# A change to a kernel

A Trainium2 kernel in raw Bass. Each change is traced through the code before it is run; then its result is given, and at the end why.

## The inputs

From the reference program:

~~~python
kernel_name = 'mk_conv_preact_d2_conv_nhwc192_93ac73'
~~~

The reference program's inputs, by name, type and shape:

~~~text
x: float32 [32, 56, 56, 192]
L0_conv_qkv_weight: float32 [576, 192]
L0_conv_qkv_bias: float32 [576]
L0_conv_proj_weight: float32 [192, 192]
L0_conv_proj_bias: float32 [192]
L0_conv_rel_bias_table: float32 [169, 6]
L1_conv_Wv: float32 [192, 192]
L1_conv_Wa: float32 [192, 486]
L1_conv_ba: float32 [486]
L1_conv_Wp: float32 [192, 192]
L1_conv_bp: float32 [192]
~~~

## The kernel

This version passes the check below. Parts that the changes do not touch are left out, as marked.

~~~python
from contextlib import ExitStack
import numpy as np
import concourse.bass as bass
from concourse import mybir
F32 = mybir.dt.float32
ALU = mybir.AluOpType
ACT = mybir.ActivationFunctionType
AX = mybir.AxisListType
B, H, W, C = 32, 56, 56, 192
HEADS, HD = 6, 32
WIN, SHIFT = 7, 3
NTOK = WIN * WIN
NWIN = H // WIN
ROW = NWIN * NTOK
CH = 96
NC = C // CH
HC = HEADS // NC
GROUPS = 32
GC = C // GROUPS
GN_EPS = 1e-5
# ... lines 21 to 27 stand in the diff
HALF = HN // 2
SX = 32
IP = 32
RAS = 60
XT = 2 * HALF + 1
TC = K * XT
AH = HC * KK * KK
BN = 6
# ... lines 36 to 40 left out
def past(eng, sem, value):
    at(eng, sem, value + 1)
# ... lines 43 to 45 left out
class Stats:
    def __init__(self, sb, sem, tag, psum, gmat, x_row, passed):
# ... lines 48 to 57 left out
        self.mm = sem("stat_mm_" + tag)
        self.psum, self.gmat, self.x_row = psum, gmat, x_row
    def rows(self, dve, i, rows):
        for row in rows:
            for c in range(NC):
                out = self.bn[:, c, bass.ds(row, 1), :].rearrange("p a n -> p (a n)")
                dve.bn_stats(out, self.x_row(i, row, c)).then_inc(self.step, 1)
# ... lines 65 to 70 left out
    def mean_mm(self, pe, i):
        pe.wait_ge(self.step, i * STAT_STEPS + 18)
        pe.matmul(self.psum[:, 0:NC], self.gmat[:, :], self.mv[:, :, 0], start=True, stop=True) \
            .then_inc(self.mm, 1)
    def spread(self, dve, i):
        dve.wait_ge(self.mm, 2 * i + 1)
# ... lines 77 to 80 left out
        dve.tensor_tensor(self.dev[:, :], self.dev[:, :], self.dev[:, :], ALU.mult) \
            .then_inc(self.step, 1)
        dve.wait_ge(self.step, i * STAT_STEPS + 21)
        dve.tensor_tensor(self.dev[:, :], self.dev[:, :], self.mv[:, :, 1], ALU.add) \
            .then_inc(self.step, 1)
    def var_mm(self, pe, i):
        pe.wait_ge(self.step, i * STAT_STEPS + 22)
        pe.matmul(self.psum[:, 0:NC], self.gmat[:, :], self.dev[:, :], start=True, stop=True) \
            .then_inc(self.mm, 1)
    def variance(self, dve, i):
        dve.wait_ge(self.mm, 2 * i + 2)
        dve.tensor_scalar(self.var[:, :], self.psum[:, 0:NC], GN_EPS, None, ALU.add).then_inc(self.step, 1)
    def root(self, act, i):
        act.wait_ge(self.step, i * STAT_STEPS + 23)
        act.activation(self.std[:, :], self.var[:, :], ACT.Sqrt).then_inc(self.rooted, 1)
    def affine(self, dve, i):
        scale = self.norm[:, bass.ds(i % 2, 1), 0, :].rearrange("p a c -> p (a c)")
        bias = self.norm[:, bass.ds(i % 2, 1), 1, :].rearrange("p a c -> p (a c)")
        dve.wait_ge(self.rooted, i + 1)
        dve.reciprocal(scale, self.std[:, :]).then_inc(self.step, 1)
        dve.wait_ge(self.step, i * STAT_STEPS + 24)
        dve.scalar_tensor_tensor(out=bias, in0=self.gmean[:, :], scalar=-1.0, in1=scale,
# ... lines 103 to 109 stand in the diff
        def sem(name):
            return ctx.enter_context(nc.semaphore(name))
        bank = [ctx.enter_context(nc.psum_tensor(f"l0_bank{i}", [128, 512], F32)) for i in range(8)]
# ... lines 113 to 134 stand in the diff
        top = sb("top", [128, PAIRS * HEADS])
        total = sb("total", [128, PAIRS * HEADS])
        rtotal = sb("rtotal", [128, PAIRS * HEADS])
        pt = sb("pt", [128, 2, 3, 128])
        o = sb("o", [128, 2, 2, ROW])
        aggregate = sb("aggregate", [CH, NC, 2])
        bn1 = sb("bn1", [CH, NC, NWIN, BN])
        consts = sem("consts")
        zeroed = sem("zeroed")
        bias_ready = sem("bias_ready")
# ... lines 145 to 152 stand in the diff
        exp_ready, total_ready, rtotal_ready = sem("exp_ready"), sem("total_ready"), sem("rtotal_ready")
        prob_ready = sem("prob_ready")
        pt_raw, pt_ready = sem("pt_raw"), sem("pt_ready")
        pv_done = sem("pv_done")
# ... lines 157 to 163 stand in the diff
        def x_row(r, c):
            return x[:, bass.ds(r % (2 * NWIN), 1), c, :].rearrange("p a (w n) -> p (a w) n", n=NTOK)
        def act_norm(act, r, i, s):
            at(act, stats.step, (i + 1) * STAT_STEPS)
# ... lines 168 to 216 stand in the diff
                     VB[64 * w:64 * w + 64, 0:2 * C].rearrange("p (a h o d) -> p a h o d", a=2, h=3, o=2)
                     [:, :, :, odd, :]) for w in range(2) for odd in range(2)]
        def dve_v(dve, r, s):
            past(dve, pv_done, 4 * (r - 1))
            dve.wait_ge(v_raw, 2 * r + 1)
            for dst, values in v_pieces(s, 0):
                dve.tensor_copy(dst, values).then_inc(v_ready[0], 1)
        def act_v(act, r, s):
            past(act, pv_done, 4 * (r - 1))
            act.wait_ge(v_raw, 2 * r + 2)
# ... lines 227 to 243 stand in the diff
            at(dve, exp_ready, r)
# ... lines 245 to 251 stand in the diff
            return s4[:, 2 * half:2 * half + 2, :, 0:NTOK].rearrange("p a h m -> p (a h) m")
        def dve_centre(dve, r, half):
            first, n = half * 2 * HEADS, 2 * HEADS
            dve.wait_ge(s_biased, 2 * r + half + 1)
            dve.tensor_reduce(top[:, first:first + n], half_of(logit, half), AX.X, ALU.max) \
                .then_inc(top_ready, 1)
            dve.wait_ge(top_ready, 2 * r + half + 1)
            dve.tensor_tensor(half_of(logit, half), half_of(logit, half),
                              top[:, first:first + n].unsqueeze(2).broadcast_to([128, n, NTOK]),
                              ALU.subtract).then_inc(centred, 1)
        def act_exp(act, r, s):
            act.wait_ge(centred, 2 * (r + 1))
            past(act, pt_raw, 4 * (r - 1))
            act.activation(prob[:, s, :, :, 0:NTOK].rearrange("p a h m -> p (a h) m"),
                           logit[:, :, :, :].rearrange("p a h m -> p (a h) m"), ACT.Exp) \
                .then_inc(exp_ready, 1)
        def dve_total(dve, r, s):
            dve.wait_ge(exp_ready, r + 1)
            at(dve, prob_ready, r)
            dve.tensor_reduce(total[:, :], prob[:, s, :, :, 0:NTOK].rearrange("p a h m -> p (a h) m"),
                              AX.X, ALU.add).then_inc(total_ready, 1)
            dve.wait_ge(total_ready, r + 1)
            dve.reciprocal(rtotal[:, :], total[:, :]).then_inc(rtotal_ready, 1)
        def pool_scale(pool, r, s):
            pool.wait_ge(rtotal_ready, r + 1)
            pr = prob[:, s, :, :, 0:NTOK].rearrange("p a h m -> p (a h) m")
            pool.tensor_tensor(pr, pr, rtotal[:, :].unsqueeze(2).broadcast_to([128, PAIRS * HEADS, NTOK]),
                               ALU.mult).then_inc(prob_ready, 1)
        def pe_turn(pe, r, s, p):
            if p == 0:
                pe.wait_ge(prob_ready, r + 1)
            past(pe, pt_ready, 4 * r + max(p - 1, 0))
            for hp in range(3):
                mm = pe.transpose(PT[p % 2][:, hp * 128:(hp + 1) * 128],
                                  prob[:, s, p, 2 * hp:2 * hp + 2, :].rearrange("p h m -> p (h m)"),
                                  ident[:, :])
            mm.then_inc(pt_raw, 1)
        def pe_attend(pe, r, s, p):
            past(pe, pt_ready, 4 * r + p + 1)
            if p == 0:
                for half in range(2):
                    pe.wait_ge(v_ready[half], 4 * (r + 1))
            if p % 2 == 0:
                past(pe, o_ready, 2 * r + p // 2)
            for w in range(2):
                col = (2 * (p % 2) + w) * NTOK
                for hp in range(3):
                    rows = 64 * (hp % 2)
                    cols = col + (hp // 2) * (ROW // 2)
                    mm = pe.matmul(OB[rows:rows + 64, cols:cols + NTOK], vbd[:, s, 2 * p + w, hp, :],
                                   pt[:, p % 2, hp, 64 * w:64 * w + NTOK], start=True, stop=True)
            mm.then_inc(pv_done, 1)
        def act_turned(act, r, p):
            past(act, pt_raw, 4 * r + p + 1)
            past(act, pv_done, 4 * r + max(p - 1, 0))
            act.activation(pt[:, p % 2, :, :].rearrange("p h n -> p (h n)"), PT[p % 2][:, 0:384],
                           ACT.Copy).then_inc(pt_ready, 1)
# ... lines 309 to 324 stand in the diff
                          start=True, stop=False)
                pe.matmul(QK[c][0:CH, 0:ROW], wp_sb[0:64, 1, c * CH:(c + 1) * CH], o[0:64, s, 1, :],
                          start=False, stop=True).then_inc(proj_raw, 1)
        def dve_residual(dve, r):
            for c in range(NC):
                dve.wait_ge(proj_raw, 2 * r + c + 1)
                row = x[:, bass.ds(r % (2 * NWIN), 1), c, :].rearrange("p a n -> p (a n)")
                dve.scalar_tensor_tensor(out=row, in0=QK[c][0:CH, 0:ROW], scalar=bp[:, c:c + 1], in1=row,
                                         op0=ALU.add, op1=ALU.add).then_inc(res_done[c], 1)
        def dve_measure(dve, r, i, row):
            for c in range(NC):
                past(dve, res_done[c], r + 1)
            past(dve, summed_up, 3 * i)
# ... lines 338 to 341 left out
                    .then_inc(measured, 1)
        def dve_sum_up(dve, i):
            dve.wait_ge(measured, 2 * NWIN * (i + 1))
            dve.sem_inc(stats.passed, 1)
            for c in range(NC):
                dve.bn_aggr(aggregate[:, c, :], bn1[:, c, :, :].rearrange("p a b -> p (a b)"))                     .then_inc(summed_up, 1)
            past(dve, summed_up, 3 * i + 2)
            dve.tensor_copy(mv1[:, bass.ds(i, 1), :, :].rearrange("p a c n -> p (a c n)"),
# ... lines 350 to 357 stand in the diff
                pe_v(pe, r + 1, 1 - s, 0)
            if attend:
                pe_turn(pe, r, s, 0)
                pe_turn(pe, r, s, 1)
            if front:
                pe_logits(pe, r + 1, 1 - s, 0)
            if attend:
                if statistics is not None:
# ... lines 366 to 380 left out
        def dve_step(dve, r, s, attend=True, front=True, last_row=0, statistics=None):
            if front:
# ... lines 383 to 388 left out
                for half in range(2):
                    dve_bias(dve, r + 1, half, last_row)
                    dve_centre(dve, r + 1, half)
            if statistics is not None:
                stats.affine(dve, statistics)
            if attend:
                dve_residual(dve, r)
            if front:
                dve_total(dve, r + 1, 1 - s)
# ... lines 398 to 404 stand in the diff
                act_turned(act, r, 2)
                act_outputs(act, r, s, 0)
                act_turned(act, r, 3)
                act_outputs(act, r, s, 1)
            if statistics is not None:
                stats.root(act, statistics)
            if image is not None:
                act_norm(act, r + 2, image, s)
            if front:
                act_v(act, r + 1, 1 - s)
                act_exp(act, r + 1, 1 - s)
        block = ctx.enter_context(nc.Block())
# ... lines 417 to 423 stand in the diff
            def load(i, slot):
                sp.dma_start(x[:, slot * NWIN:(slot + 1) * NWIN, :, :].rearrange("p a c n -> p (a c n)"),
                             x_in[bass.ds(i, 1), :, :].rearrange("a p n -> (a p) n")).then_inc(x_loaded, 16)
            def store(i, slot):
                for c in range(NC):
                    past(sp, res_done[c], NWIN * (i + 1))
                sp.dma_start(x1[bass.ds(i, 1), :, :].rearrange("a p n -> (a p) n"),
                             x[:, slot * NWIN:(slot + 1) * NWIN, :, :].rearrange("p a c n -> p (a c n)")) \
# ... lines 432 to 436 left out
            with sp.Fori(0, B // 2 - 1) as pair:
                for slot in range(2):
                    store(2 * pair + slot, slot)
                    sp.wait_ge(x_loaded, 16 * (2 * pair + slot + 2))
                    sp.wait_ge(measured, 2 * NWIN * (2 * pair + slot + 1))
                    load(2 * pair + slot + 2, slot)
            for slot in range(2):
                store(B - 2 + slot, slot)
# ... lines 445 to 453 stand in the diff
                    pool_scale(pool, i * NWIN + 2 * p + 1, 1)
                    pool_scale(pool, i * NWIN + 2 * p + 2, 0)
                pool_scale(pool, i * NWIN + 7, 1)
                if not last:
                    pool_scale(pool, i * NWIN + 8, 0)
            with pool.Fori(0, B - 1) as i:
                image(i, False)
            image(B - 1, True)
# ... lines 462 to 476 stand in the diff
            stats.spread(dve, 0)
            stats.variance(dve, 0)
            stats.affine(dve, 0)
            dve_step(dve, -1, 1, attend=False)
            def image(i, last):
                def pair(j0, step_rows=0, last_pair=False):
                    for k in range(2):
                        dve_step(dve, i * NWIN + j0 + k, k, front=not (last and last_pair and k == 1),
# ... lines 485 to 487 left out
                        if step_rows is not None and not last:
                            dve.wait_ge(x_loaded, 16 * (i + 2))
                            first = step_rows + 2 * k
                            stats.rows(dve, i + 1, (first, first + 1))
                pair(0, None)
                with dve.Fori(1, 3) as p:
                    pair(2 * p, 4 * p - 4)
                if not last:
                    stats.aggregate(dve, i + 1)
                pair(6, None, True)
                dve_sum_up(dve, i)
            with dve.Fori(0, B - 1) as i:
                image(i, False)
# ... lines 501 to 508 stand in the diff
            act_step(act, -1, 1, attend=False, image=0)
            def image(i, last):
                def pair(j0, last_pair=False):
                    for k in range(2):
                        end = last and last_pair
                        act_step(act, i * NWIN + j0 + k, k, front=not (end and k == 1),
                                 image=None if end else i + 1 if last_pair else i,
                                 statistics=i + 1 if last_pair and k == 0 and not last else None)
                with act.Fori(0, 3) as p:
                    pair(2 * p)
                if not last:
                    act.wait_ge(x_loaded, 16 * (i + 2))
                pair(6, True)
            with act.Fori(0, B - 1) as i:
                image(i, False)
            image(B - 1, True)
# ... lines 525 to 531 stand in the diff
            def image(i, last):
                def pair(j0, last_pair=False):
                    for k in range(2):
                        pe_step(pe, i * NWIN + j0 + k, k, front=not (last and last_pair and k == 1),
                                statistics=i + 1 if last_pair and k == 0 and not last else None)
                with pe.Fori(0, 3) as p:
                    pair(2 * p)
                pair(6, True)
            with pe.Fori(0, B - 1) as i:
                image(i, False)
            image(B - 1, True)
def outlook_layer(nc, x1, mv, out, w_v, w_a, b_a, w_proj, b_proj, gmat_d):
    with ExitStack() as ctx:
        def sb(name, shape):
            return ctx.enter_context(nc.sbuf_tensor(name, shape, F32))
        def sem(name):
            return ctx.enter_context(nc.semaphore(name))
        bank = [ctx.enter_context(nc.psum_tensor(f"l1_bank{i}", [128, 512], F32)) for i in range(8)]
        OB, VB = bank[0:6], bank[6:8]
# ... lines 551 to 554 left out
        NH = NG * HC
# ... lines 556 to 558 left out
        SLOTS = 4
        TSLOTS = HC
        ZSLOTS = 2
        ops = NWIN // SLOTS
        rows = sb("rows", [CH, SLOTS, NC, ROW])
        wv = sb("wv", [CH, NC, C])
        wa = sb("wa", [CH, NC, 2 * AH])
        ba = sb("ba", [128, AH])
        wp_sb = sb("wp1", [CH, NC, C])
        bp = sb("bp1", [CH, NC])
        gmat = sb("gmat1", [CH, CH])
        norm = sb("norm1", [CH, 2, B, NC])
        xn = sb("xn1", [CH, 2, NC, 2, RAS, SX])
# ... lines 572 to 575 left out
        total = sb("total1", [128, HALF, HC * KK])
# ... lines 577 to 580 left out
        consts, zeroed, passed = sem("consts1"), sem("zeroed1"), sem("passed1")
# ... lines 582 to 593 left out
        o_raw, o_ready = sem("o1_raw"), sem("o1_ready")
        folded, y_ready = sem("folded"), sem("y_ready")
        proj_raw, res_done = sem("proj1_raw"), sem("res1_done")
# ... lines 597 to 603 left out
        def pe_norms(pe):
            pe.matmul(STATS_PSUM, gmat[:, :], flat(mv[:, :, :, 0]), start=True, stop=True).then_inc(normed, 1)
            pe.wait_ge(normed, 5)
            pe.matmul(STATS_PSUM, gmat[:, :], flat(mv[:, :, :, 0]), start=True, stop=True).then_inc(normed, 1)
            pe.wait_ge(normed, 7)
        def dve_norms(dve):
# ... lines 610 to 614 left out
            dve.tensor_tensor(flat(mv[:, :, :, 0]), flat(mv[:, :, :, 0]), flat(mv[:, :, :, 0]), ALU.mult) \
                .then_inc(normed, 1)
            dve.wait_ge(normed, 4)
            dve.tensor_tensor(flat(mv[:, :, :, 0]), flat(mv[:, :, :, 0]), flat(mv[:, :, :, 1]), ALU.add) \
                .then_inc(normed, 1)
            dve.wait_ge(normed, 6)
            dve.tensor_scalar(flat(mv[:, :, :, 0]), STATS_PSUM, GN_EPS, None, ALU.add).then_inc(normed, 1)
            scale, bias = flat(norm[:, 0, :, :]), flat(norm[:, 1, :, :])
            dve.wait_ge(normed, 8)
            dve.reciprocal(scale, flat(mv[:, :, :, 0])).then_inc(normed, 1)
            dve.wait_ge(normed, 9)
            dve.scalar_tensor_tensor(out=bias, in0=bias, scalar=-1.0, in1=scale,
                                     op0=ALU.mult, op1=ALU.mult).then_inc(normed, 1)
# ... lines 628 to 632 left out
        def norm_pieces(i, s, row):
            first = WIN * row + SHIFT + 1
            return [(xn[:, s, c, f, first:first + WIN, SHIFT + 1:SX].rearrange("p r (w n) -> p w r n", n=WIN),
                     rows[:, row % SLOTS, c, f * ROW // 2:(f + 1) * ROW // 2]
# ... lines 637 to 639 left out
        def dve_norm(dve, i, s, row):
            dve.wait_ge(x_loaded[row % SLOTS], 16 * (ops * i + row // SLOTS + 1))
            if row == 0:
                past(dve, v_raw, NG * NB * (i - 1))
            dve.sem_inc(passed, 1)
            for raster, x, scale, shift in norm_pieces(i, s, row):
                dve.tensor_scalar(raster, x, scale, shift, ALU.mult, ALU.add).then_inc(xn_raw, 1)
        def pool_wrap_xn(pool, i, s):
            pool.wait_ge(xn_raw, NORMS * NWIN * (i + 1))
            pool.sem_inc(passed, 1)
            for c in range(NC):
                pool.tensor_copy(xn[:, s, c, 0, SHIFT + 1:RAS, 1:SHIFT + 1],
                                 xn[:, s, c, 1, SHIFT + 1:RAS, SX - SHIFT:SX]).then_inc(xn_ready, 1)
                pool.tensor_copy(xn[:, s, c, 1, SHIFT + 1:RAS, 0:SHIFT + 1],
                                 xn[:, s, c, 0, SHIFT + 1:RAS, 2 * HALF:SX]).then_inc(xn_ready, 1)
            pool.wait_ge(xn_ready, 6 * i + 4)
            pool.sem_inc(passed, 1)
            for c in range(NC):
                pool.tensor_copy(xn[:, s, c, :, 1:SHIFT + 1, :], xn[:, s, c, :, H + 1:RAS, :]) \
                    .then_inc(xn_ready, 1)
        def dve_pool(dve, i, s, c):
            dve.wait_ge(xn_ready, 6 * (i + 1))
            for n in range(4 * c, 4 * c + 4):
# ... lines 663 to 665 left out
                dve.tensor_tensor(rowsum[:, :, :], xn[:, s, c, f, r0:r1:2, 1:2 * HALF + 1],
                                  xn[:, s, c, f, r0 + 1:r1 + 1:2, 1:2 * HALF + 1], ALU.add) \
# ... lines 668 to 670 left out
                dve.tensor_tensor(pooled[:, c, :, f, i0:i0 + HALF].rearrange("p j i -> p i j"),
                                  pair[:, :, :, 0], pair[:, :, :, 1], ALU.add).then_inc(pooled_ready, 1)
        def pe_logits(pe, i):
            pe.wait_ge(pooled_ready, POOLS * (i + 1))
            for jp in range(JP):
# ... lines 676 to 679 left out
                for j in range(2):
                    for kc in range(NC):
                        for hc in range(NC):
                            mm = pe.matmul(VB[(jp + 1) % 2][64 * hc:64 * hc + 64, j * AH:(j + 1) * AH],
                                           pooled[:, kc, 2 * jp + j, :, :].rearrange("p f i -> p (f i)"),
                                           wa[:, kc, hc * AH:(hc + 1) * AH], start=(kc == 0), stop=(kc == NC - 1))
                mm.then_inc(a_raw, 1)
# ... lines 687 to 690 left out
        def dve_logits(dve, i, jp):
# ... lines 692 to 694 left out
            dve.scalar_tensor_tensor(out=a[:, 2 * jp:2 * jp + 2, :],
                                     in0=VB[(jp + 1) % 2][:, 0:2 * AH].rearrange("p (j a) -> p j a", j=2),
                                     scalar=0.25, in1=ba[:, :].unsqueeze(1).broadcast_to([128, 2, AH]),
                                     op0=ALU.mult, op1=ALU.add).then_inc(a_biased, 1)
        def dve_top(dve, i, n):
            dve.wait_ge(a_biased, JP * i + PARTS[n].stop // 2)
            at(dve, a_scaled, HC * i)
            dve.tensor_reduce(of_part(n), part(n), AX.X, ALU.max).then_inc(top_ready, 1)
        def dve_centre(dve, i, n):
            dve.wait_ge(top_ready, 2 * i + n + 1)
            top = of_part(n).unsqueeze(2).broadcast_to([128, len(PARTS[n]) * HC * KK, KK])
            dve.tensor_tensor(part(n), part(n), top, ALU.subtract).then_inc(a_centred, 1)
        def act_exp(act, i, n):
            act.wait_ge(a_centred, 2 * i + n + 1)
            act.activation(part(n), part(n), ACT.Exp, scale=QSCALE).then_inc(a_exp, 1)
        def dve_total(dve, i, n):
            dve.wait_ge(a_exp, 2 * i + n + 1)
            dve.tensor_reduce(of_part(n), part(n), AX.X, ALU.add).then_inc(total_ready, 1)
# ... lines 713 to 725 left out
        def pool_scale(pool, i, h):
            pool.wait_ge(rtotal_ready, 2 * (i + 1))
            head = a[:, :, h * PP:(h + 1) * PP].rearrange("P j (p q) -> P j p q", q=KK)
            pool.tensor_tensor(head, head, total[:, :, h * KK:(h + 1) * KK].unsqueeze(3)
                               .broadcast_to([128, HALF, KK, KK]), ALU.mult).then_inc(a_scaled, 1)
# ... lines 731 to 733 left out
            pool.wait_ge(a_scaled, HC * i + h + 1)
            pool.tensor_tensor(left, left, right, ALU.add).then_inc(a_ready, 1)
        def act_spread(act, i, hs):
            g, h = hs // HC, hs % HC
            act.wait_ge(a_ready, HC * i + h + 1)
            at(act, t_ready, NH * i + hs + 1 - ZSLOTS)
            for p0, p1 in ((0, 2 * K), (2 * K, KK)):
                if p0:
                    act.wait_ge(z_begun, K * (NH * i + hs + 1))
                for qy in range(K):
# ... lines 744 to 748 left out
                    act.activation(diagonal, src, ACT.Copy).then_inc(z_ready if p0 else z_begun, 1)
        def dve_turn(dve, i, hs):
            dve.wait_ge(z_ready, K * (NH * i + hs + 1))
            past(dve, o_raw, NB * (NG * i + hs // HC))
            dve.transpose(t[:, hs % TSLOTS, :], z[:, hs % ZSLOTS, :]).then_inc(t_ready, 1)
        def pe_values(pe, i, g, s):
            c, f = g // 2, g % 2
            for kb in range(NB):
# ... lines 757 to 759 left out
                for k, row in enumerate(bank_rows[kb]):
                    for kc in range(NC):
                        mm = pe.matmul(VB[kb % 2][0:CH, k * CH:(k + 1) * CH],
                                       xn[:, s, kc, f, 2 * row:2 * row + K, :].rearrange("p r x -> p (r x)"),
                                       wv[:, kc, c * CH:(c + 1) * CH], start=(kc == 0), stop=(kc == NC - 1))
                mm.then_inc(v_raw, 1)
        def act_values(act, i, g, kb):
            past(act, v_raw, NB * (NG * i + g) + kb + 1)
            r = bank_rows[kb]
            act.activation(v[:, r.start:r.stop, :].rearrange("p i d -> p (i d)"),
                           VB[kb % 2][0:CH, 0:len(r) * CH], ACT.Copy).then_inc(v_ready, 1)
        def pe_heads(pe, i, g):
            pe.wait_ge(t_ready, NH * i + HC * (g + 1))
            if g == 0:
                past(pe, res_done, 2 * NWIN * i)
            for kb in range(NB):
                pe.wait_ge(v_ready, NB * (NG * i + g) + kb + 1)
                if g > 0:
                    pe.wait_ge(o_ready, NB * (NG * i + g - 1) + kb + 1)
                for k, row in enumerate(bank_rows[kb]):
                    for h in range(HC):
                        turned = t[:, (HC * g + h) % TSLOTS, :].rearrange("p (n i) -> p n i", i=IP)
                        mm = pe.matmul(OB[kb][32 * h:32 * h + 32, k * TC:(k + 1) * TC],
                                       v[:, row, HD * h:HD * (h + 1)], turned[:, :, row],
                                       start=True, stop=True)
                mm.then_inc(o_raw, 1)
        def act_outputs(act, i, g, kb):
            past(act, o_raw, NB * (NG * i + g) + kb + 1)
            past(act, folded, FOLDS * i + FOLDED[g])
            r = bank_rows[kb]
            act.activation(o[:, r.start:r.stop, :].rearrange("p i n -> p (i n)"),
                           OB[kb][0:CH, 0:len(r) * TC], ACT.Copy).then_inc(o_ready, 1)
        def pool_fold(pool, i, g):
            c, f = g // 2, g % 2
            pool.wait_ge(o_ready, NB * (NG * i + g + 1))
            if g == 0:
                past(pool, proj_raw, 2 * NWIN * i)
# ... lines 797 to 802 left out
            for n, (py, x0, x1_, add) in enumerate(steps):
# ... lines 804 to 807 left out
                if add:
                    past(pool, folded, FOLDS * i + FOLDED[g] + n)
                    pool.tensor_tensor(dst, dst, src, ALU.add).then_inc(folded, 1)
                else:
                    pool.tensor_copy(dst, src).then_inc(folded, 1)
        def pool_wrap_y(pool, i):
            past(pool, folded, FOLDS * (i + 1))
# ... lines 815 to 821 left out
        def proj_bank(row, c):
            return OB[2 * (row % 3) + c][0:CH, 0:ROW]
        def pe_proj(pe, i):
            pe.wait_ge(y_ready, 4 * (i + 1))
            for row in range(NWIN):
                if row >= 3:
                    past(pe, res_done, 2 * (NWIN * i + row - 2))
                first = WIN * row + SHIFT + 1
                for c in range(NC):
                    for kc in range(NC):
                        mm = pe.matmul(proj_bank(row, c), wp_sb[:, kc, c * CH:(c + 1) * CH],
                                       y[:, kc, first:first + WIN, SHIFT + 1:RAS]
                                       .rearrange("p r (w n) -> p w r n", n=WIN),
                                       start=(kc == 0), stop=(kc == NC - 1))
                    mm.then_inc(proj_raw, 1)
        def dve_residual(dve, i, row):
            dve.wait_ge(res_loaded[row % SLOTS], 16 * (ops * i + row // SLOTS + 1))
            for c in range(NC):
                past(dve, proj_raw, 2 * (NWIN * i + row) + c + 1)
                r = rows[:, row % SLOTS, c, :]
                dve.scalar_tensor_tensor(out=r, in0=proj_bank(row, c), scalar=bp[:, c:c + 1], in1=r,
                                         op0=ALU.add, op1=ALU.add).then_inc(res_done, 1)
# ... lines 844 to 851 left out
        def _(sp):
            for src, dst in ((w_v, wv[:, :, :]), (w_a, wa[:, :, :]), (w_proj, wp_sb[:, :, :]),
                             (b_proj, bp[:, :]), (gmat_d, gmat[:, :]),
                             (b_a[0:1, :].broadcast_to([64, AH]), ba[0:64, :]),
                             (b_a[1:2, :].broadcast_to([64, AH]), ba[64:128, :])):
                sp.dma_start(dst, src).then_inc(consts, 16)
            def dram_row(dram, i, row):
                return dram[bass.ds(i, 1), :, NC * ROW * row:NC * ROW * (row + 1)].rearrange("a p n -> (a p) n")
            def ring(row):
                return rows[:, row % SLOTS, :, :].rearrange("p c n -> p (c n)")
            def load_for_norm(i):
                for row in range(NWIN):
                    if row < SLOTS:
                        past(sp, out_stored[row], 16 * ops * (i - 1))
                    else:
                        sp.wait_ge(xn_raw, NORMS * (NWIN * i + row - SLOTS + 1))
                    sp.dma_start(ring(row), dram_row(x1, i, row)).then_inc(x_loaded[row % SLOTS], 16)
            def load_for_residual(i, row):
                sp.dma_start(ring(row), dram_row(x1, i, row)).then_inc(res_loaded[row % SLOTS], 16)
            def wait_stored(i, row):
                past(sp, out_stored[row % SLOTS], 16 * (ops * i + row // SLOTS + 1))
            def image(i, s, last):
                if not last:
                    load_for_norm(i + 1)
                for row in range(SLOTS):
                    if last:
                        past(sp, out_stored[row], 16 * ops * i)
# ... lines 879 to 881 left out
                for row in range(NWIN):
                    past(sp, res_done, 2 * (NWIN * i + row + 1))
# ... lines 884 to 894 left out
        def _(pool):
            start_at_one(pool, o_raw, v_raw, folded, proj_raw, res_done, *out_stored)
            for t0 in (xn[:, :, :, :, :, :], pooled[:, :, :, :, :], z[:, :, :], y[:, :, :, :]):
                pool.memset(t0, 0.0).then_inc(zeroed, 1)
            pool_wrap_xn(pool, 0, 0)
            for h in range(HC):
                pool_scale(pool, 0, h)
            def image(i, s, last):
# ... lines 903 to 907 left out
                if not last:
                    for h in range(HC):
# ... lines 910 to 912 left out
        def _(dve):
            dve.wait_ge(consts, 16 * 7)
            dve.wait_ge(zeroed, 4)
# ... lines 916 to 921 left out
            for hs in range(HC):
                dve_turn(dve, 0, hs)
            def image(i, s, last):
                for g in range(NG):
# ... lines 926 to 930 left out
                    if g < NG - 1:
                        for h in range(HC):
                            dve_turn(dve, i, HC * (g + 1) + h)
# ... lines 934 to 941 left out
        def _(act):
            act.wait_ge(zeroed, 4)
# ... lines 944 to 955 left out
            def image(i, s, last):
                act_spread(act, i, HC)
                for g in range(NG):
                    more = g < NG - 1
                    nxt = HC * (g + 1)
# ... lines 961 to 964 left out
                    if more:
                        for kb in range(NB):
# ... lines 967 to 969 left out
                            if kb == 3 and g < NG - 2:
                                act_spread(act, i, nxt + HC)
# ... lines 972 to 975 left out
        def _(pe):
            pe.wait_ge(consts, 16 * 7)
            pe.wait_ge(zeroed, 4)
            pe_norms(pe)
            pe_logits(pe, 0)
            pe_values(pe, 0, 0, 0)
            def image(i, s, last):
                for g in range(NG):
                    pe_heads(pe, i, g)
                    if g < NG - 1:
                        pe_values(pe, i, g + 1, s)
                if not last:
                    pe_logits(pe, i + 1)
# ... lines 989 to 999 stand in the diff
    cuts = ((0, H - WIN), (H - WIN, H - SHIFT), (H - SHIFT, H))
    for n, (h0, h1) in enumerate(cuts):
        for m, (w0, w1) in enumerate(cuts):
            region[h0:h1, w0:w1] = 3 * n + m
    win = region.reshape(NWIN, WIN, NWIN, WIN).transpose(0, 2, 1, 3).reshape(NWIN, NWIN, NTOK)
    out = np.zeros((2, PADW, 2, PAIRS, NTOK), np.float32)
    for last_row, wy in enumerate((0, NWIN - 1)):
        for wx in range(NWIN):
            differ = win[wy, wx][:, None] != win[wy, wx][None, :]
            out[wx % 2, :NTOK, last_row, wx // 2] = np.where(differ, np.float32(-100), np.float32(0))
    return out.reshape(128, 2, PAIRS, NTOK)
def rel_index():
    coords = np.stack(np.meshgrid(np.arange(WIN), np.arange(WIN), indexing="ij")).reshape(2, -1)
    rel = coords[:, :, None] - coords[:, None, :] + WIN - 1
    return rel[0] * (2 * WIN - 1) + rel[1]
def column_first(w):
    w = w.reshape(-1, HEADS, K, K, KK).transpose(0, 1, 3, 2, 4)
    return np.ascontiguousarray(w.reshape(-1, HEADS * KK * KK))
def to_windows(x):
    x = np.roll(x, (-SHIFT, -SHIFT), axis=(1, 2))
    x = x.reshape(B, NWIN, WIN, NWIN, WIN, NC, CH).transpose(0, 6, 1, 5, 3, 2, 4)
    return np.ascontiguousarray(x.reshape(B, CH, NWIN * NC * ROW))
def from_windows(x):
    x = x.reshape(B, CH, NWIN, NC, NWIN, WIN, WIN).transpose(0, 2, 5, 4, 6, 3, 1)
    return np.ascontiguousarray(np.roll(x.reshape(B, H, W, C), (SHIFT, SHIFT), axis=(1, 2)))
def kernel(**inputs):
    import concourse.bacc as _bacc
    from concourse.bass_utils import run_bass_kernel_spmd as _run
# ... lines 1028 to 1050 stand in the diff
        "b_a": column_first(a["L1_conv_ba"]).reshape(NC, AH),
        "w_proj1": chunked(a["L1_conv_Wp"]),
        "b_proj1": np.ascontiguousarray(a["L1_conv_bp"].reshape(NC, CH).T),
    }
    nc = _bacc.Bacc("TRN2", target_bir_lowering=False, num_devices=1)
    aps = [nc.dram_tensor("in_" + name, v.shape, F32, kind="ExternalInput").ap() for name, v in arrays.items()]
    out = nc.dram_tensor("out", [B, CH, NWIN * NC * ROW], F32, kind="ExternalOutput").ap()
    preact_block(nc, *aps, out)
    r = _run(nc, [{"in_" + k: v for k, v in arrays.items()}], core_ids=[0])
    return from_windows(r.results[0]["out"])
~~~

## The check

Each version is built for the chip and then run in the instruction-level simulator with its race detector on. The run must end, and the outputs must be finite and agree with the reference within bounds. A version can fail by a data race, a semaphore race, a deadlock, NaN or inf, wrong values, a read of memory that it has not written, or a refusal by the build. The simulator fills memory that was never written with NaN and refuses most reads of bytes that still belong to an earlier tile.

## Change 1, to the kernel above

~~~diff
--- before.py
+++ after.py
@@ -21,7 +21,8 @@
 PADW = 64
 PAIRS = NWIN // 2
 QSCALE = HD ** -0.5
-LOGIT = HC * NTOK
+QH = 128 // HD
+RH = HEADS - QH
 K = 3
 KK = K * K
 HN = H // 2
@@ -103,7 +104,7 @@
                                  op0=ALU.mult, op1=ALU.mult).then_inc(self.step, 1)
     def affine_of(self, i, c):
         return (self.norm[:, bass.ds(i % 2, 1), 0, c], self.norm[:, bass.ds(i % 2, 1), 1, c])
-def window_layer(nc, x_in, x1, mv1, w_qkv, b_qk, b_v, w_proj, b_proj, rel, mask, gmat_d, kmask_d, ident_d):
+def window_layer(nc, x_in, x1, mv1, w_qkv, w_proj, b_proj, rel, mask, gmat_d, kmask_d, ident_d):
     with ExitStack() as ctx:
         def sb(name, shape):
             return ctx.enter_context(nc.sbuf_tensor(name, shape, F32))
@@ -113,22 +114,20 @@
         QK, VB, PT, OB = bank[0:2], bank[2], bank[5:7], bank[7]
         SB = bank[3:5]
         x = sb("x", [CH, 2 * NWIN, NC, ROW])
-        wqkv = sb("wqkv", [CH, NC, 3 * C])
+        wqkv = sb("wqkv", [CH + 1, NC, 3 * C])
         wp_sb = sb("wp_sb", [128, 2, C])
-        bqk = sb("bqk", [CH, 4])
-        bqs = sb("bqs", [CH, NC])
-        bkm = sb("bkm", [CH, HC])
-        bv = sb("bv", [128, 2])
         bp = sb("bp", [CH, NC])
         gmat = sb("gmat", [CH, CH])
-        kmask = sb("kmask", [CH, HC])
+        kmask = sb("kmask", [128, QH])
         ident = sb("ident", [128, 128])
         rel_sb = sb("rel_sb", [128, HEADS, NTOK])
         mask_sb = sb("mask_sb", [128, 2, PAIRS, NTOK])
         bias = sb("bias", [128, 2, PAIRS, HEADS, NTOK])
-        xn = sb("xn", [CH, 2, NC, NWIN, PADW])
-        q = sb("q", [CH, 2, NC, NWIN, PADW])
-        kbd = sb("kbd", [CH, 2, NC, HC, ROW])
+        xn = sb("xn", [CH + 1, 2, NC, NWIN, PADW])
+        q = sb("q", [128, 2, NWIN, PADW])
+        kbd = sb("kbd", [128, 2, QH, ROW])
+        q_rest = sb("q_rest", [64, 2, NWIN, PADW])
+        kbd_rest = sb("kbd_rest", [64, 2, RH, ROW])
         vbd = sb("vbd", [128, 2, NWIN, 3, 2 * HD])
         logit = sb("logit", [128, PAIRS, HEADS, NTOK])
         prob = sb("prob", [128, 2, PAIRS, HEADS, PADW])
@@ -145,8 +144,8 @@
         x_loaded = sem("x_loaded")
         x_stored = sem("x_stored")
         xn_ready = sem("xn_ready")
-        q_raw, q_ready = sem("q_raw"), sem("q_ready")
-        k_raw, k_first, k_second = sem("k_raw"), sem("k_first"), sem("k_second")
+        qk_raw = sem("qk_raw")
+        q_ready, k_ready, rest_ready = sem("q_ready"), sem("k_ready"), sem("rest_ready")
         v_raw, v_ready = sem("v_raw"), [sem("v_first"), sem("v_second")]
         s_raw, s_biased = sem("s_raw"), sem("s_biased")
         top_ready, centred = sem("top_ready"), sem("centred")
@@ -157,7 +156,7 @@
         o_raw, o_ready = sem("o_raw"), sem("o_ready")
         proj_raw, res_done = sem("proj_raw"), [sem("res_first"), sem("res_second")]
         measured, summed_up = sem("measured"), sem("summed_up")
-        NCONST = 11
+        NCONST, ZEROED = 9, 7
         stats = Stats(sb, sem, "l0", OB[0:CH, :], gmat,
                       lambda i, row, c: x[:, bass.ds((i * NWIN + row) % (2 * NWIN), 1), c, :]
                       .rearrange("p a n -> p (a n)"), sem("passed"))
@@ -168,49 +167,48 @@
             at(act, v_raw, 2 * (r - 1))
             for c in range(NC):
                 scale, shift = stats.affine_of(i, c)
-                act.activation(xn[:, s, c, :, 0:NTOK], x_row(r, c), ACT.Identity, bias=shift,
+                act.activation(xn[0:CH, s, c, :, 0:NTOK], x_row(r, c), ACT.Identity, bias=shift,
                                scale=scale).then_inc(xn_ready, 1)
-        def pe_qk(pe, r, s, which):
+        def pe_qk(pe, r, s):
             pe.wait_ge(xn_ready, 2 * (r + 1))
-            for c in range(NC):
-                if which == 0:
-                    past(pe, res_done[c], r - 1)
+            for n in range(3):
+                if n < 2:
+                    past(pe, res_done[n], r - 1)
                 else:
-                    pe.wait_ge(q_ready, 2 * r + c + 1)
+                    pe.wait_ge(q_ready, r + 1)
                 for kc in range(NC):
-                    mm = pe.matmul(QK[c][0:CH, 0:ROW], wqkv[:, kc, which * C + c * CH:which * C + (c + 1) * CH],
-                                   xn[:, s, kc, :, 0:NTOK], start=(kc == 0), stop=(kc == NC - 1))
-                mm.then_inc(k_raw if which else q_raw, 1)
+                    rows = CH + kc
+                    mm = pe.matmul(QK[n % 2][:, 0:ROW], wqkv[0:rows, kc, n * 128:(n + 1) * 128],
+                                   xn[0:rows, s, kc, :, 0:NTOK], start=(kc == 0), stop=(kc == NC - 1))
+                mm.then_inc(qk_raw, 1)
+        def windows(s2):
+            return s2.rearrange("p (w n) -> p w n", n=NTOK)
         def act_q(act, r, s):
             past(act, s_raw, 2 * (r - 1))
-            for c in range(NC):
-                act.wait_ge(q_raw, 2 * r + c + 1)
-                act.activation(q[:, s, c, :, 0:NTOK],
-                               QK[c][0:CH, 0:ROW].rearrange("p (w n) -> p w n", n=NTOK), ACT.Identity,
-                               bias=bqs[:, c:c + 1], scale=QSCALE).then_inc(q_ready, 1)
+            act.wait_ge(qk_raw, 3 * r + 1)
+            act.activation(q[:, s, :, 0:NTOK], windows(QK[0][:, 0:ROW]), ACT.Copy, scale=QSCALE) \
+                .then_inc(q_ready, 1)
+            act.wait_ge(qk_raw, 3 * r + 3)
+            act.activation(q_rest[:, s, :, 0:NTOK], windows(QK[0][0:64, 0:ROW]), ACT.Copy, scale=QSCALE) \
+                .then_inc(rest_ready, 1)
+            for h in range(RH):
+                act.activation(kbd_rest[HD * h:HD * (h + 1), s, h, :],
+                               QK[0][64 + HD * h:64 + HD * (h + 1), 0:ROW], ACT.Copy).then_inc(rest_ready, 1)
         def dve_k(dve, r, s):
             past(dve, s_raw, 2 * (r - 1))
-            dve.wait_ge(k_raw, 2 * r + 1)
-            dve.scalar_tensor_tensor(
-                out=kbd[:, s, 0, :, :],
-                in0=QK[0][0:CH, 0:ROW].unsqueeze(1).broadcast_to([CH, HC, ROW]),
-                scalar=bqk[:, NC:NC + 1],
-                in1=kmask[:, :].unsqueeze(2).broadcast_to([CH, HC, ROW]),
-                op0=ALU.add, op1=ALU.mult).then_inc(k_first, 1)
-        def act_k(act, r, s):
-            past(act, s_raw, 2 * (r - 1))
-            act.wait_ge(k_raw, 2 * r + 2)
-            for h in range(HC):
-                act.activation(kbd[:, s, 1, h, :], QK[1][0:CH, 0:ROW], ACT.Identity,
-                               bias=bkm[:, h:h + 1], scale=kmask[:, h:h + 1]).then_inc(k_second, 1)
+            dve.wait_ge(qk_raw, 3 * r + 2)
+            dve.tensor_tensor(kbd[:, s, :, :], QK[1][:, 0:ROW].unsqueeze(1).broadcast_to([128, QH, ROW]),
+                              kmask[:, :].unsqueeze(2).broadcast_to([128, QH, ROW]), ALU.mult) \
+                .then_inc(k_ready, 1)
         def pe_v(pe, r, s, half):
             at(pe, v_ready[1 - half], 4 * (r + half))
             for p in range(2):
                 for kc in range(NC):
+                    rows = CH + kc
                     mm = pe.matmul(VB[:, p * C:(p + 1) * C],
-                                   xn[:, s, kc, 4 * half + 2 * p:4 * half + 2 * p + 2, :]
+                                   xn[0:rows, s, kc, 4 * half + 2 * p:4 * half + 2 * p + 2, :]
                                    .rearrange("p w n -> p (w n)"),
-                                   wqkv[:, kc, 2 * C:3 * C], start=(kc == 0), stop=(kc == NC - 1))
+                                   wqkv[0:rows, kc, 2 * C:3 * C], start=(kc == 0), stop=(kc == NC - 1))
             mm.then_inc(v_raw, 1)
         def v_pieces(s, half):
             return [(vbd[64 * odd:64 * odd + 64, s, 4 * half + w:4 * half + w + 3:2, :, odd * HD:(odd + 1) * HD],
@@ -227,17 +225,17 @@
             for dst, values in v_pieces(s, 1):
                 act.activation(dst, values, ACT.Copy).then_inc(v_ready[1], 1)
         def pe_logits(pe, r, s, half):
-            pe.wait_ge(k_first, r + 1)
-            pe.wait_ge(k_second, HC * (r + 1))
+            pe.wait_ge(k_ready, r + 1)
+            pe.wait_ge(rest_ready, (1 + RH) * (r + 1))
             at(pe, s_biased, 2 * r + half)
             for p in range(2):
                 for w in range(2):
                     win = 4 * half + 2 * p + w
-                    for c in range(NC):
-                        mm = pe.matmul(SB[p][64 * w:64 * w + 64, c * LOGIT:(c + 1) * LOGIT],
-                                       q[:, s, c, win, :],
-                                       kbd[:, s, c, :, win * NTOK:(win + 1) * NTOK],
-                                       start=True, stop=True)
+                    rows, keys = slice(64 * w, 64 * w + 64), slice(win * NTOK, (win + 1) * NTOK)
+                    pe.matmul(SB[p][rows, 0:QH * NTOK], q[:, s, win, :], kbd[:, s, :, keys],
+                              start=True, stop=True)
+                    mm = pe.matmul(SB[p][rows, QH * NTOK:HEADS * NTOK], q_rest[:, s, win, :],
+                                   kbd_rest[:, s, :, keys], start=True, stop=True)
             mm.then_inc(s_raw, 1)
         def dve_bias(dve, r, half, last_row):
             past(dve, s_raw, 2 * r + half + 1)
@@ -245,7 +243,7 @@
             for p in range(2):
                 add = dve.tensor_tensor(
                     logit[:, 2 * half + p, :, :].rearrange("p h m -> p (h m)"),
-                    SB[p][:, 0:2 * LOGIT],
+                    SB[p][:, 0:HEADS * NTOK],
                     bias[:, last_row, 2 * half + p, :, :].rearrange("p h m -> p (h m)"), ALU.add)
             add.then_inc(s_biased, 1)
         def half_of(s4, half):
@@ -309,16 +307,15 @@
         def act_outputs(act, r, s, half):
             past(act, pv_done, 4 * r + 2 * half + 2)
             lo, hi = half * (ROW // 2), (half + 1) * (ROW // 2)
-            act.activation(o[:, s, 0, lo:hi], OB[:, 0:ROW // 2], ACT.Identity, bias=bv[:, 0:1])
-            act.activation(o[0:64, s, 1, lo:hi], OB[0:64, ROW // 2:ROW], ACT.Identity,
-                           bias=bv[0:64, 1:2]).then_inc(o_ready, 1)
+            act.activation(o[:, s, 0, lo:hi], OB[:, 0:ROW // 2], ACT.Copy)
+            act.activation(o[0:64, s, 1, lo:hi], OB[0:64, ROW // 2:ROW], ACT.Copy).then_inc(o_ready, 1)
         def pe_proj(pe, r, s, k_after):
             past(pe, o_ready, 2 * (r + 1))
             for c in range(NC):
                 if k_after and c == 0:
-                    pe.wait_ge(k_first, r + 2)
+                    pe.wait_ge(rest_ready, (1 + RH) * (r + 2))
                 elif k_after:
-                    pe.wait_ge(k_second, HC * (r + 2))
+                    pe.wait_ge(k_ready, r + 2)
                 else:
                     past(pe, res_done[c], r)
                 pe.matmul(QK[c][0:CH, 0:ROW], wp_sb[:, 0, c * CH:(c + 1) * CH], o[:, s, 0, :],
@@ -350,8 +347,7 @@
                             aggregate[:, :, :].rearrange("p c n -> p (c n)")).then_inc(summed_up, 1)
         def pe_step(pe, r, s, attend=True, front=True, statistics=None):
             if front:
-                pe_qk(pe, r + 1, 1 - s, 0)
-                pe_qk(pe, r + 1, 1 - s, 1)
+                pe_qk(pe, r + 1, 1 - s)
             if statistics is not None:
                 stats.mean_mm(pe, statistics)
             if front:
@@ -398,7 +394,6 @@
         def act_step(act, r, s, attend=True, front=True, image=None, statistics=None):
             if front:
                 act_q(act, r + 1, 1 - s)
-                act_k(act, r + 1, 1 - s)
             if attend:
                 act_turned(act, r, 0)
                 act_turned(act, r, 1)
@@ -417,7 +412,7 @@
         @block.sync
         def _(sp):
             for src, dst in ((w_qkv, wqkv[:, :, :]), (w_proj[0:128, :], wp_sb[:, 0, :]),
-                             (w_proj[128:192, :], wp_sb[0:64, 1, :]), (b_qk, bqk[:, :]), (b_v, bv[:, :]),
+                             (w_proj[128:192, :], wp_sb[0:64, 1, :]),
                              (b_proj, bp[:, :]), (gmat_d, gmat[:, :]), (kmask_d, kmask[:, :]),
                              (ident_d, ident[:, :]), (rel, rel_sb[:, :, :]), (mask, mask_sb[:, :, :, :])):
                 sp.dma_start(dst, src).then_inc(consts, 16)
@@ -445,9 +440,11 @@
         @block.gpsimd
         def _(pool):
             start_at_one(pool, *res_done, summed_up, s_raw, pv_done, pt_raw, pt_ready, o_ready)
-            for t in (xn[:, :, :, :, NTOK:PADW], q[:, :, :, :, NTOK:PADW], prob[:, :, :, :, NTOK:PADW],
-                      vbd[:, :, :, :, :]):
+            for t in (xn[:, :, :, :, NTOK:PADW], q[:, :, :, NTOK:PADW], q_rest[:, :, :, NTOK:PADW],
+                      kbd_rest[:, :, :, :], prob[:, :, :, :, NTOK:PADW], vbd[:, :, :, :, :]):
                 pool.memset(t, 0.0).then_inc(zeroed, 1)
+            pool.wait_ge(zeroed, ZEROED - 1)
+            pool.memset(xn[CH:CH + 1, :, 1, :, 0:NTOK], 1.0).then_inc(zeroed, 1)
             pool_scale(pool, 0, 0)
             def image(i, last):
                 with pool.Fori(0, 3) as p:
@@ -462,15 +459,13 @@
         @block.vector
         def _(dve):
             dve.wait_ge(consts, 16 * NCONST)
-            dve.tensor_scalar(bqs[:, :], bqk[:, 0:NC], QSCALE, None, ALU.mult).then_inc(bias_ready, 1)
-            dve.tensor_scalar(bkm[:, :], kmask[:, :], bqk[:, 3:4], None, ALU.mult).then_inc(bias_ready, 1)
             for last_row in range(2):
                 for p in range(PAIRS):
                     dve.tensor_tensor(bias[:, last_row, p, :, :], rel_sb[:, :, :],
                                       mask_sb[:, last_row, p, :].unsqueeze(1)
                                       .broadcast_to([128, HEADS, NTOK]), ALU.add).then_inc(bias_ready, 1)
-            dve.wait_ge(bias_ready, 10)
-            dve.wait_ge(zeroed, 4)
+            dve.wait_ge(bias_ready, 2 * PAIRS)
+            dve.wait_ge(zeroed, ZEROED)
             dve.wait_ge(x_loaded, 16)
             stats.rows(dve, 0, range(NWIN))
             stats.aggregate(dve, 0)
@@ -501,8 +496,7 @@
             image(B - 1, True)
         @block.scalar
         def _(act):
-            act.wait_ge(zeroed, 4)
-            act.wait_ge(bias_ready, 10)
+            act.wait_ge(zeroed, ZEROED)
             act.wait_ge(x_loaded, 16)
             stats.root(act, 0)
             act_norm(act, 0, 0, 0)
@@ -525,7 +519,7 @@
         @block.tensor
         def _(pe):
             pe.wait_ge(consts, 16 * NCONST)
-            pe.wait_ge(zeroed, 4)
+            pe.wait_ge(zeroed, ZEROED)
             stats.mean_mm(pe, 0)
             stats.var_mm(pe, 0)
             pe_step(pe, -1, 1, attend=False)
@@ -989,11 +983,11 @@
                     pe_values(pe, i + 1, 0, 1 - s)
                 pe_proj(pe, i)
             images(pe, image)
-def preact_block(nc, x, w_qkv, b_qk, b_v, w_proj, b_proj, rel, mask, gmat, kmask, ident, w_v, w_a, b_a,
+def preact_block(nc, x, w_qkv, w_proj, b_proj, rel, mask, gmat, kmask, ident, w_v, w_a, b_a,
                  w_proj1, b_proj1, out):
     x1 = nc.dram_tensor("x1_scratch", [B, CH, NWIN * NC * ROW], F32, kind="Internal").ap()
     with nc.sbuf_tensor("mv1", [CH, B, NC, 2], F32) as mv1:
-        window_layer(nc, x, x1, mv1, w_qkv, b_qk, b_v, w_proj, b_proj, rel, mask, gmat, kmask, ident)
+        window_layer(nc, x, x1, mv1, w_qkv, w_proj, b_proj, rel, mask, gmat, kmask, ident)
         outlook_layer(nc, x1, mv1, out, w_v, w_a, b_a, w_proj1, b_proj1, gmat)
 def shift_mask():
     region = np.zeros((H, W), np.float32)
@@ -1028,23 +1022,21 @@
     a = {k: np.asarray(v) for k, v in inputs.items()}
     def chunked(w):
         return np.ascontiguousarray(w.reshape(NC, CH, -1).transpose(1, 0, 2))
-    qkv_b = a["L0_conv_qkv_bias"]
-    b_v = np.zeros((128, 2), np.float32)
-    b_v[:, 0] = qkv_b[2 * C:2 * C + 128]
-    b_v[0:64, 1] = qkv_b[2 * C + 128:]
+    order = np.r_[0:128, C:C + 128, 128:C, C + 128:2 * C, 2 * C:3 * C]
+    w_qkv = np.zeros((CH + 1, NC, 3 * C), np.float32)
+    w_qkv[:CH] = chunked(a["L0_conv_qkv_weight"][order].T)
+    w_qkv[CH, 1] = a["L0_conv_qkv_bias"][order]
     rel = np.zeros((2, PADW, HEADS, NTOK), np.float32)
     rel[:, :NTOK] = a["L0_conv_rel_bias_table"][rel_index()].transpose(0, 2, 1)[None]
     arrays = {
         "x": to_windows(a["x"]),
-        "w_qkv": chunked(a["L0_conv_qkv_weight"].T),
-        "b_qk": np.ascontiguousarray(qkv_b[:2 * C].reshape(4, CH).T),
-        "b_v": b_v,
+        "w_qkv": w_qkv,
         "w_proj": np.ascontiguousarray(a["L0_conv_proj_weight"].T),
         "b_proj": np.ascontiguousarray(a["L0_conv_proj_bias"].reshape(NC, CH).T),
         "rel": rel.reshape(128, HEADS, NTOK),
         "mask": shift_mask(),
         "gmat": np.kron(np.eye(CH // GC), np.full((GC, GC), 1.0 / GC)).astype(np.float32),
-        "kmask": np.kron(np.eye(HC), np.ones((HD, 1))).astype(np.float32),
+        "kmask": np.kron(np.eye(QH), np.ones((HD, 1))).astype(np.float32),
         "ident": np.eye(128, dtype=np.float32),
         "w_v": chunked(a["L1_conv_Wv"]),
         "w_a": chunked(column_first(a["L1_conv_Wa"])),
~~~

### Trace

1. The diff, hunk by hunk.
   - `LOGIT` gives way to `QH = 4`, `RH = 2`.
   - The signature drops `b_qk, b_v`.
   - `wqkv` and `xn` grow to 97 partitions. `bqk`, `bqs`, `bkm`, `bv` go. `kmask`, `q`, `kbd` change shape, and `q_rest`, `kbd_rest` appear.
   - Semaphores become `qk_raw`, `q_ready`, `k_ready`, `rest_ready`. `NCONST, ZEROED = 9, 7`.
   - `act_norm` writes partitions 0:96. `pe_qk` makes three 128-column products through QK[0], QK[1], QK[0].
   - `act_q` also makes the rest of q and k. `dve_k` covers four heads. `act_k` goes. `pe_v` gets the 97th row.
   - `pe_logits` runs two matmuls per window. `dve_bias` changes a name. `act_outputs` loses its bias.
   - `pe_proj` swaps its two waits. The step functions drop calls.
   - Loads, memsets, start waits, argument lists and host arrays follow.

2. Who writes the 97th row? Pool zeroes `xn[:, :, :, :, NTOK:PADW]` on all 97 partitions, then sets `xn[CH:CH + 1, :, 1, :, 0:NTOK]` to 1.0, both slots, chunk 1. Chunk 0's tokens on partition 96 stay unwritten. The reads use `rows = CH + kc`: 96 rows for kc=0 and 97 for kc=1, so the unwritten bytes are never touched. `act_norm` writes only 0:96. In `wqkv`, row 96 comes from the host array, whose chunk 1 holds the bias. Padding tokens keep 0 on that row, so v at padding stays 0.

3. Start counts. Pool issues six memsets, waits for `ZEROED - 1` = 6, then issues the seventh. ACT, DVE and PE wait for 7. The load list holds w_qkv, two w_proj parts, b_proj, gmat, kmask, ident, rel and mask: 9, matching `16 * NCONST`. `bias_ready` gets 2*4 = 8 increments and DVE waits `2 * PAIRS` = 8. Does ACT lose an ordering with the dropped `bias_ready` wait? It reads no DMA-loaded constant any more: its inputs are x (wait on `x_loaded`), DVE's statistics, and PSUM. Closed.

4. QK banks, row r=0. PE writes QK[0] (qk_raw 1) and QK[1] (qk_raw 2), then waits `q_ready` >= 1. ACT waits qk_raw >= 1, copies q out of QK[0], and sets q_ready to 1. Only then does PE overwrite QK[0] (qk_raw 3). ACT waits for 3 and reads partitions 0:64, 64:96 and 96:128, making rest_ready 3. DVE waits for qk_raw >= 2 and reads QK[1], a bank that PE leaves alone meanwhile. No reader shares a bank with a writer.

5. Next user of QK. In step r=-1 there is no projection, and `pe_qk` for row 1 waits for res_done >= 1, which is its start value. Can it overwrite QK[0] under ACT's row-0 read? `pe_logits` for row 0 lies between on PE, and it waits `rest_ready` >= 3 and `k_ready` >= 1. Those cover both banks. In a middle step r=5, `pe_proj` with c=0 waits rest_ready >= 3*7 = 21, which is seven rows, 0 to 6, and with c=1 waits k_ready >= 7. Bank 0's last reader is ACT and bank 1's is DVE, so the swap of waits fits the swap of readers. In the final step front is false and the wait is on `res_done`, whose residual reads both banks; rows 96 to 127 had their reads covered by row 223's logits.

6. Slots of q, q_rest, kbd, kbd_rest. `past(act, s_raw, 2 * (r - 1))` and the same in `dve_k`: for r=2 this is value 3 against a start of 1, so both logits halves of row 0 are done. Slot 0 is then free. `pe_logits` no longer waits for q_ready itself, but PE has waited for it inside `pe_qk` of the same row. Kept.

7. Could the new middle wait close a cycle? PE's third product needs only ACT's first copy, and that needs qk_raw 3r+1 and older logits. ACT's later wait needs the third product. The second product needs `res_done[1]` for row r - 2, produced by DVE before its total of row r - 1. None of these depends on later work of PE. The `act_step` keeps `act_q` at its head, ahead of `act_turned`. The call to `dve_k` in lines 383 to 388 is not printed; its signature is unchanged.

8. Operands. `wqkv[0:97, kc, n*128:(n+1)*128]` is 128 columns; the moving side is 8*49 = 392, within one bank. Logits: 4*49 = 196 columns at 0:196 with K=128, then 2*49 = 98 at 196:294 with K=64. Each is a single start/stop group, so the second's clearing of has_written bits harms nothing; the PSUM page of the Trainium skill says the data stays. Do the two form different row tiles in one bank? K=128 covers the array rows of K=64, so they are not disjoint row tiles that could run side by side. `kbd_rest` copies move partitions 64 and 96 to 0 and 32; `v_pieces` similarly pairs `VB[64 * w` with `vbd[64 * odd`, a cross-partition copy with quadrant starts. `dve_k` has one PSUM input and one SBUF input, legal. The Pool memset at partition 96 is in SBUF.

9. Values. `order` puts q heads 0-3, k heads 0-3, q rest, k rest, v. Product 2's partitions 0:64 are q heads 4,5 and 64:128 are k heads 4,5, as `act_q` reads them. `kbd_rest` off-diagonals are zeroed by Pool for both slots and never rewritten; `kbd` is written whole through `kmask` [128, 4]. Columns run heads 0 to 5, as `bias` expects. The scale applied to q+b equals the earlier scaled bias. The v bias moves inside the softmax average, whose weights sum to 1. ACTIVATE with Copy and an immediate scale fits `func(scale * in + bias)` on the skill's ScalarE page.

10. Space: q 8192 becomes 4096 + 4096; kbd 18816 becomes 12544 + 6272; the small biases go. No growth. Argument order: `arrays` gives x, w_qkv, w_proj, b_proj, rel, mask, gmat, kmask, ident, matching both signatures. The 97-partition load runs on one DMA engine with few descriptors, which costs only time.

11. Weighing: no fault was met. The riskiest access is PE's second write of QK[0] within a row, closed by `pe.wait_ge(q_ready, r + 1)`, with the later overwrite closed by `pe.wait_ge(rest_ready, (1 + RH) * (r + 2))`. The forecast is a pass, with leftover doubt on the unprinted step lines.

Verdict before the run: it passes the check (chance of passing: 90 in 100).

### Result

The version passed the check.

## Why change 1 passed

A near version failed with a data race:

~~~text
RaceCondition: Serialization hazard (Pool instruction with Q7 core 6 writing SBUF partitions 96-111 then Pool instruction with Q7 core 0 writing SBUF partitions 96-111): the earlier instruction is Pool instruction #10 and engine Pool is only synchronized with Pool instructions through #4 when the current instruction issues; two Q7 cores both reading, or both writing, the same 16 SBUF partitions at the same time can corrupt data and hang the Pool engine (seen on trn2 hardware). Make the Pool engine wait for the earlier instruction's completion before it issues the current one.
Earlier instruction:
[cut]
~~~

From that version to this one:

~~~diff
--- before.py
+++ after.py
@@ -444,4 +444,5 @@
                       kbd_rest[:, :, :, :], prob[:, :, :, :, NTOK:PADW], vbd[:, :, :, :, :]):
                 pool.memset(t, 0.0).then_inc(zeroed, 1)
+            pool.wait_ge(zeroed, ZEROED - 1)
             pool.memset(xn[CH:CH + 1, :, 1, :, 0:NTOK], 1.0).then_inc(zeroed, 1)
             pool_scale(pool, 0, 0)
~~~

The place most easily broken is the last start-up memset. The first six Pool memsets cover operands starting at partition 0; `xn[CH:CH + 1, :, 1, :, 0:NTOK]` starts at partition 96.

Q7 cores are counted from the operand's start partition. So core 0 writes partition 96 there, while core 6 writes that group in a memset starting at partition 0 and reaching it. The bytes do not overlap: the `xn` padding fill takes `NTOK:PADW` and the ones take `0:NTOK`. The hazard is two cores writing the same 16 partitions at once, and the message says this can corrupt data and hang the Pool engine on trn2. The GPSIMD page adds that consecutive Pool instructions are no barrier between cores.

`pool.wait_ge(zeroed, ZEROED - 1)` closes it. Six memsets each add 1 to `zeroed`, and the wait for 6 holds the seventh until all have completed.

The near version lacks only this line. Its message has core 6 and then core 0 writing 96-111, with Pool synchronized through #4 while #10 is the earlier instruction. Instruction #10 is not tied to a source line; it is likely one of the memsets of `xn`, `q`, `prob` or `vbd`, which all reach partition 96. The decisive rule comes from the message. A chip run is not run.

The trace in hindsight. The forecast was right, but the deciding hazard was never examined. Step 3 counts six memsets and the wait for 6 correctly, yet gives that wait no purpose. Step 8 clears the partition-96 memset with "is in SBUF", without asking which Q7 core writes it.

One count in step 5 is false: "row 223's logits". There are 32 * 8 = 256 rows, so the last is row 255. Step 6 says that `pe_logits` "no longer" waits for `q_ready`, but it did not before the change either; that wait was already in `pe_qk`. Step 3's list of ACT's inputs leaves out `logit`, which `act_exp` reads after its wait on `centred`; its conclusion stands, since `logit` is not loaded by DMA.

The order and semaphore arguments of steps 4 to 6 otherwise recount correctly, and the simulator run ended without deadlock or wrong values, settling step 7's doubt there. Step 7 rests partly on left-out lines, including the call to `dve_k`.

To carry over. When a Pool instruction with a new start partition is added beside Pool instructions starting elsewhere, count the Q7 cores from each operand's start and check that a completion wait separates two different cores writing the same 16 partitions, even where no byte overlaps.
